# A change to a kernel

A Trainium2 kernel in raw Bass. Each change is traced through the code before it is run; then its result is given, and at the end why.

## The inputs

From the reference program:

~~~python
kernel_name = 'mk_gnn_preln_d1_gnn_r64_f679d0'
~~~

The reference program's inputs, by name, type and shape:

~~~text
x: float32 [100000, 128]
src: int32 [50000]
dst: int32 [50000]
edge_attr_16: float32 [50000, 16]
edge_type_2: int32 [50000]
L0_gnn_W1: float32 [146, 128]
L0_gnn_b1: float32 [128]
L0_gnn_W2: float32 [128, 128]
L0_gnn_b2: float32 [128]
L0_gnn_Ws: float32 [128, 128]
L0_gnn_bs: float32 [128]
L0_gnn_gamma: float32 [128]
L0_gnn_beta: float32 [128]
~~~

## The kernel

This version passes the check below. Parts that the changes do not touch are left out, as marked.

~~~python
from contextlib import ExitStack
import numpy as np
import concourse.bass as bass
from concourse import mybir
P = 128
D = 128
N = 100000
E = 50000
EF = 16
TYPES = 2
G = 4
BLK = G * P
EB = -(-E // BLK)
ET = EB * G
EP = EB * BLK
NB = -(-N // BLK)
NP = NB * BLK
PAIR = 2 * P
PAIRS = NP // PAIR
ROW = D + 4
DST = D
QL = 32
QH = -(-PAIRS // QL)
PAIR_BITS, QL_BITS = 8, 5
# ... lines 25 to 40 stand in the diff
        self.turn, self.slot = turn, slot
    @property
    def n(self):
        return self.turn * U + self.slot
    def back(self, k):
        return Step(self.turn + (self.slot - k) // U, (self.slot - k) % U)
    def use(self, ring):
# ... lines 48 to 67 stand in the diff
    ctx = ExitStack()
    with ctx:
        def sb(name, shape, dt=f32):
            return ctx.enter_context(nc.sbuf_tensor(name, shape, dt))
        def pb(name, shape, dt=f32):
            return ctx.enter_context(nc.psum_tensor(name, shape, dt))
        def sem(name):
            return ctx.enter_context(nc.semaphore(name))
        cst = sb("cst", [P, C_END])
        ident = cst[:, C_ID:C_ID + P]
        slot_of = cst[:, C_SLOT:C_SLOT + PAIR]
        tri = cst[:, C_TRI:C_TRI + P]
        w1_x = sb("w1_x", [D, D])
        w1_e = sb("w1_e", [TYPES + EF, D])
# ... lines 82 to 85 left out
        bs_bc = sb("bs_bc", [P, BLK])
        gamma_bc = sb("gamma_bc", [P, D])
        beta_bc = sb("beta_bc", [P, D])
        pick_rows = sb("pick_rows", [P, P], bf16)
        bs_parts = sb("bs_parts", [P, BLK], bf16)
        bs_hi = sb("bs_hi", [P, BLK], bf16)
        bs_rest = sb("bs_rest", [P, BLK])
        src_sb = sb("src_sb", [P, ET], i32)
        dst_sb = sb("dst_sb", [P, ET], i32)
        next_sb = sb("next_sb", [P, ET], i32)
        dst_f = sb("dst_f", [P, ET])
        next_f = sb("next_f", [P, ET])
        q_int = sb("q_int", [P, 2, ET], i32)
# ... lines 99 to 104 stand in the diff
        upto = sb("upto", [QH, QL])
        total = sb("total", [QH, 2])
        offset = sb("offset", [QH, 2])
        is_sorted = sb("is_sorted", [QH, 2])
        tab_f = sb("tab_f", [QH, QL, 2])
        tab_i = sb("tab_i", [QH, QL, 2], i32)
        table = sb("table", [1, QH * QL * 2], i32)
# ... lines 112 to 121 stand in the diff
        xn = sb("xn", [P, 2, G, D])
        hT = sb("hT", [D, 2, BLK])
# ... lines 124 to 149 stand in the diff
        s_x = [sem(f"x_loaded{i}") for i in range(U)]
        s_win = [sem(f"windows_loaded{i}") for i in range(R)]
        s_winx = [sem(f"extra_windows_loaded{i}") for i in range(4)]
        s_out = [sem(f"out_stored{i}") for i in range(R)]
        s_set = sem("setup_chain")
        s_passed = sem("waits_passed")
# ... lines 156 to 162 stand in the diff
        e_idx = sem("edge_indices")
        e_stats = sem("edge_stats")
        e_mom = sem("edge_moments")
# ... lines 166 to 182 stand in the diff
        n_sel = sem("node_sel")
        n_xb = sem("node_x_beta")
        n_u = sem("node_u")
        n_r = sem("node_r")
        n_stats2 = sem("node_stats2")
# ... lines 188 to 194 stand in the diff
        def extra_slot(s, q):
            return 2 * (s.slot % 2) + q
        def wait_ahead(eng, semaphore, value):
            eng.wait_ge(semaphore, value)
            eng.sem_inc(s_passed, 1)
        def load_table(eng, s):
            row = table[0:1, bass.ds(s.n * 4, 4)]
            _, v = nc.values_load_multi_w_load_instructions(
                row, engines=[eng.engine], min_val=0, max_val=EP,
                skip_runtime_bounds_check_because="the table's entries are at most EP by its construction")
            return v
        block = ctx.enter_context(nc.Block())
        @block.sync
        def _(sp):
            sp.dma_start(src_sb[:, :], src).then_inc(s_idx, 16)
# ... lines 210 to 215 stand in the diff
            sp.dma_start(w2_sb[:, :], w2).then_inc(s_w, 16)
            sp.dma_start(b1_col[:, :], b1).then_inc(s_w, 16)
            sp.dma_start(b2_bc[:, :], b2.partition_broadcast(P)).then_inc(s_w, 16)
            sp.dma_start(ws_sb[:, :], ws).then_inc(s_w, 16)
# ... lines 220 to 242 stand in the diff
            sp.wait_ge(s_tab, 16)
            sp.wait_ge(s_pad, 16)
            for i in range(R):
                sp.wait_ge(s_mst[i], 16 * len(range(i, EB, R)))
# ... lines 247 to 249 left out
            def node_step(s):
                if s.exists(NB):
# ... lines 252 to 266 stand in the diff
                        es = extra_slot(e, q)
                        with sp.If(v[2 * q + 1] > 0):
                            with sp.Fori(0, v[2 * q + 1]) as c:
                                sp.wait_ge(x_used[es], sp.snap(doubles[es]) + 1)
                                first = nc.s_assert_within(
                                    v[2 * q] + P + c * (2 * P), 0, EP,
                                    skip_runtime_bounds_check_because="windows past the first start before EP")
                                sp.dma_start(win_x[:, es, :, :],
# ... lines 275 to 286 stand in the diff
        def _(pool):
            nc.gpsimd.memset(pad_rows[:, :, :], -1.0).then_inc(s_fill, 1)
            pool.wait_ge(s_idx, 16)
            def edge_step(s):
                free = s.back(U)
                if free.exists(EB):
                    pool.wait_ge(e_norm, free.n + 1)
                nc.gpsimd.tensor_copy(idx[:, s.slot, :], src_sb[:, bass.ds(s.n * G, G)]).then_inc(e_idx, 1)
                wait_ahead(pool, e_idx, s.n + 1)
                for g in range(G):
                    pool.indirect_dma_start(
                        out=xg[:, s.slot, g, :], out_offset=None, in_=x,
                        in_offset=bass.IndirectOffsetOnAxis(ap=idx[:, s.slot, g:g + 1], axis=0),
                    ).then_inc(s_gather[s.slot], 16)
# ... lines 301 to 338 stand in the diff
                    if h.back(2).exists(NB):
                        act.wait_ge(n_u, h.back(2).n + 1)
# ... lines 341 to 358 stand in the diff
            def link(ins):
                chain[0] += 1
                ins.then_inc(s_set, 1)
                dve.wait_ge(s_set, chain[0])
            nc.vector.memset(msg[:, :, :, :], 0.0)
            link(nc.vector.memset(ones[:, :], 1.0))
            dve.wait_ge(s_w, 160)
            dve.wait_ge(s_cst, 16)
            nc.vector.tensor_copy(pick_rows[:, :], cst[:, C_ROWS:C_ROWS + P])
            link(nc.vector.tensor_copy(bs_hi[:, :], bs_bc[:, :]))
            nc.vector.tensor_copy(bs_parts[0:32, :], bs_hi[0:32, :])
            link(nc.vector.tensor_tensor(bs_rest[:, :], bs_bc[:, :], bs_hi[:, :], ALU.subtract))
            link(nc.vector.tensor_copy(bs_hi[:, :], bs_rest[:, :]))
            nc.vector.tensor_copy(bs_parts[32:64, :], bs_hi[32:64, :])
# ... lines 373 to 378 stand in the diff
                                    ALU.bitwise_and)
            nc.vector.tensor_copy(dst_f[:, :], dst_sb[:, :])
            link(nc.vector.tensor_copy(next_f[:, :], next_sb[:, :]))
            nc.vector.tensor_copy(q_f[:, :, :], q_int[:, :, :])
            link(nc.vector.tensor_tensor(next_f[:, :], next_f[:, :], dst_f[:, :], ALU.is_lt))
            nc.vector.tensor_reduce(falls[:, 0:1], next_f[:, :], axis=AX.X, op=ALU.add)
            nc.vector.tensor_reduce(falls[:, 1:2], next_f[:, :], axis=AX.X, op=ALU.add)
            for hot, k, n in ((hot_h, 0, QH), (hot_l, 1, QL)):
                last = nc.vector.tensor_tensor(hot[:, :, :], q_f[:, k, :].unsqueeze(2).to_broadcast([P, ET, n]),
                                               cst[:, C_QL:C_QL + n].unsqueeze(1).to_broadcast([P, ET, n]), ALU.is_equal)
            last.then_inc(s_hot, 1)
            def edge_step(s):
                if s.exists(EB):
                    dve.wait_ge(s_gather[s.slot], (s.turn + 1) * (16 * G))
                    for g in range(G):
                        last = nc.vector.bn_stats(stats[:, s.slot % 2, g, :], xg[:, s.slot, g, :])
                    last.then_inc(e_stats, 1)
# ... lines 396 to 422 stand in the diff
                        dve.wait_ge(s_mst[m.slot % R], m.use(R) * 16)
                    nc.vector.tensor_copy(msg[:, m.slot % R, :, DST], dst_f[:, bass.ds(m.n * G, G)])
# ... lines 425 to 439 stand in the diff
            link(nc.vector.tensor_scalar(tab_f[:, :, 1], count[:, :], total[:, 0:1], float(P - 1), ALU.max, ALU.add))
            link(nc.vector.tensor_copy(tab_i[:, :, :], tab_f[:, :, :]))
            nc.vector.tensor_scalar(tab_i[:, :, 1], tab_i[:, :, 1], 8, None, ALU.arith_shift_right).then_inc(s_tabi, 1)
            dve.wait_ge(s_tab, 16)
# ... lines 444 to 493 stand in the diff
                            with dve.Fori(0, v[2 * q + 1]):
                                done = dve.snap(doubles[es])
# ... lines 496 to 547 stand in the diff
                    if s.back(2).exists(EB):
                        pe.wait_ge(e_h, s.back(2).n + 1)
# ... lines 550 to 559 stand in the diff
                    pe.wait_ge(e_h, z.n + 1)
                    nc.tensor.matmul(ps_z[z.slot % 2][:, :], w1_x[:, :], hT[:, z.slot % 2, :], start=False, stop=True)\
                      .then_inc(e_z, 1)
                m = s.back(2)
                if m.exists(EB):
                    pe.wait_ge(e_t, m.n + 1)
                    if m.back(2).exists(EB):
                        pe.wait_ge(e_msg, m.back(2).n + 1)
                    for g in range(G):
                        last = nc.tensor.matmul(ps_m[m.slot % 2][:, g * D:(g + 1) * D],
# ... lines 570 to 577 stand in the diff
            for reg in doubles:
                pe.reg_mov(reg, 0)
            for i in range(4):
                pe.sem_inc(x_used[i], 1)
            def node_step(s):
                if s.exists(NB):
                    pe.wait_ge(n_norm, s.n + 1)
                    if s.back(2).exists(NB):
                        pe.wait_ge(n_h, s.back(2).n + 1)
                    else:
                        pe.wait_ge(e_h, EB)
                    for g in range(G):
                        last = nc.tensor.transpose(ps_t[s.slot % 2][:, g * P:(g + 1) * P], xn[:, s.slot % 2, g, :], ident)
                    last.then_inc(n_tr, 1)
                u = s.back(1)
                if u.exists(NB):
                    v = load_table(pe, u)
                    ps_u = ps_m[u.slot % 2]
                    if u.back(2).exists(NB):
                        pe.wait_ge(n_r, u.back(2).n + 1)
                    else:
                        pe.wait_ge(e_msg, EB)
# ... lines 600 to 604 left out
                    for q in range(2):
                        es = extra_slot(u, q)
                        with pe.If(v[2 * q + 1] > 0):
                            with pe.Fori(0, v[2 * q + 1]) as c:
                                pe.wait_ge(x_sel[es], pe.snap(doubles[es]) + 1)
                                for w in range(2):
                                    for k in range(2):
                                        g = 2 * q + k
                                        last = nc.tensor.matmul(ps_u[:, g * D:(g + 1) * D],
                                                                sel_x[:, es, w, k * P:(k + 1) * P], win_x[:, es, w, 0:D],
                                                                start=False, stop=False)
                                last.then_inc(x_used[es], 1)
                                pe.reg_add(doubles[es], doubles[es], 1)
                    pe.wait_ge(n_sel, u.n + 1)
                    for q in range(2):
                        for k in range(2):
                            g = 2 * q + k
                            last = nc.tensor.matmul(ps_u[:, g * D:(g + 1) * D], sel[:, u.slot % 2, q, k * P:(k + 1) * P],
                                                    win[:, u.slot % R, q, 0:D], start=False, stop=(g == G - 1))
                    last.then_inc(n_u, 1)
            run_blocks(pe, NB, 1, node_step)
def kernel(x, src, dst, edge_attr_16, edge_type_2, L0_gnn_W1, L0_gnn_b1, L0_gnn_W2, L0_gnn_b2, L0_gnn_Ws, L0_gnn_bs,
# ... lines 627 to 629 left out
    def padded(a, rows, fill=0):
        a = np.asarray(a)
        whole = np.full((rows,) + a.shape[1:], fill, a.dtype)
# ... lines 633 to 639 stand in the diff
    consts[:, C_SLOT:C_SLOT + PAIR] = np.arange(PAIR).reshape(P, 2).T.reshape(1, PAIR)
    consts[:, C_BASE:C_BASE + PAIRS] = -np.arange(0, NP, PAIR)
# ... lines 642 to 652 stand in the diff
    arrays = {f"in_{k}": np.ascontiguousarray(a) for k, a in arrays.items()}
    nc = bacc.Bacc("TRN2", target_bir_lowering=False, num_devices=1)
    args = [nc.dram_tensor(k, a.shape, mybir.dt.from_np(a.dtype), kind="ExternalInput").ap() for k, a in arrays.items()]
    out = nc.dram_tensor("out", (NP, D), mybir.dt.float32, kind="ExternalOutput").ap()
    build(nc, *args, out)
    result = run_bass_kernel_spmd(nc, [arrays], core_ids=[0])
    return result.results[0]["out"][:N]
~~~

## The check

Each version is built for the chip and then run in the instruction-level simulator with its race detector on. The run must end, and the outputs must be finite and agree with the reference within bounds. A version can fail by a data race, a semaphore race, a deadlock, NaN or inf, wrong values, a read of memory that it has not written, or a refusal by the build. The simulator fills memory that was never written with NaN and refuses most reads of bytes that still belong to an earlier tile.

## Change 1, to the kernel above

~~~diff
--- before.py
+++ after.py
@@ -25,16 +25,19 @@
 EPS = 1e-5
 U = 8
 R = 4
-PEEL = 1
+DVE_TILES = 3
 C_ID = 0
 C_SLOT = C_ID + P
 C_BASE = C_SLOT + PAIR
 C_QL = C_BASE + PAIRS
 C_TRI = C_QL + QL
 C_ROWS = C_TRI + P
-C_TYPE = C_ROWS + P
-C_EPS = C_TYPE + 1
-C_END = C_EPS + 1
+C_EPS = C_ROWS + P
+C_DIAG = C_EPS + 1
+C_FOLD = C_DIAG + G * QL
+C_END = C_FOLD + QH
+SEG = ET // G
+assert NB == 2 * EB and SEG <= P and G * QH <= P
 assert 1 << PAIR_BITS == PAIR and 1 << QL_BITS == QL and QH <= P
 class Step:
     def __init__(self, turn, slot):
@@ -48,20 +51,21 @@
         return self.turn * (U // ring) + self.slot // ring
     def exists(self, total):
         return not isinstance(self.turn, int) or 0 <= self.n < total
-def run_blocks(eng, total, lag, step):
+def run_blocks(eng, total, lag, step, peel=1):
     turns = total // U
-    for n in range(PEEL * U):
+    for n in range(peel * U):
         step(Step(n // U, n % U))
-    with eng.Fori(PEEL, turns) as turn:
+    with eng.Fori(peel, turns) as turn:
         for slot in range(U):
             step(Step(turn, slot))
     for n in range(turns * U, total + lag):
         step(Step(n // U, n % U))
-def build(nc, x, src, dst, dst_next, type_rows, ef_rows, w1, b1, w2, b2, ws, bs, gamma, beta, consts, out):
+def build(nc, x, src, dst, dst_next, types, ef_rows, w1, b1, w2, b2, ws, bs, gamma, beta, consts, out):
     f32, bf16, i32 = mybir.dt.float32, mybir.dt.bfloat16, mybir.dt.int32
     ALU, ACT = mybir.AluOpType, mybir.ActivationFunctionType
     AX = mybir.AxisListType
     messages = nc.dram_tensor("messages", (EP + 2 * P, ROW), f32, kind="Internal").ap()
+    hot_types = nc.dram_tensor("hot_types", (TYPES, ET, P), f32, kind="Internal").ap()
     msg_store = messages[0:EP, :].rearrange("(p b g) r -> b p g r", p=P, g=G)
     x_rows = x.rearrange("(b q p k) d -> b p q (k d)", q=2, p=P, k=2)
     out_rows = out.rearrange("(b q p k) d -> b p q (k d)", q=2, p=P, k=2)
@@ -99,6 +103,10 @@
         q_f = sb("q_f", [P, 2, ET])
         hot_h = sb("hot_h", [P, ET, QH], bf16)
         hot_l = sb("hot_l", [P, ET, QL], bf16)
+        type_sb = sb("type_sb", [P, ET], i32)
+        type_hot = sb("type_hot", [P, TYPES, ET])
+        type_turned = sb("type_turned", [SEG, TYPES, G * P])
+        counts = sb("counts", [G * QH, G * QL])
         falls = sb("falls", [P, 2])
         ones = sb("ones", [P, P])
         count = sb("count", [QH, QL])
@@ -112,10 +120,15 @@
         pad_rows = sb("pad_rows", [P, 2, ROW])
         xg = sb("xg", [P, U, G, D])
         idx = sb("idx", [P, U, G], i32)
-        ty = sb("ty", [TYPES, R, BLK], i32)
         ez = sb("ez", [TYPES + EF, R, BLK])
         msg = sb("msg", [P, R, G, ROW])
         stats = sb("stats", [P, 2, G, 6])
+        shift = sb("shift", [P, 2, G])
+        x_stats = sb("x_stats", [P, 2, 2 * G, 6])
+        x_moments = sb("x_moments", [P, 2, 2 * G, 2])
+        x_mv = sb("x_mv", [P, NB * G, 2])
+        x_rstd = sb("x_rstd", [P, NB * G])
+        x_shift = sb("x_shift", [P, NB * G])
         moments = sb("moments", [P, R, G, 2])
         std = sb("std", [P, R, G])
         rstd = sb("rstd", [P, 2, G])
@@ -124,26 +137,31 @@
         tT = sb("tT", [D, 2, BLK])
         xb = sb("xb", [P, U, G, D])
         win = sb("win", [P, R, 2, ROW])
+        rel = sb("rel", [P, R, 2])
         sel = sb("sel", [P, 2, 2, PAIR])
         win_x = sb("win_x", [P, 4, 2, ROW])
         sel_x = sb("sel_x", [P, 4, 2, PAIR])
-        r = sb("r", [P, R, G, D])
+        r = sb("r", [P, U, G, D])
         stats2 = sb("stats2", [P, 2, G, 6])
         moments2 = sb("moments2", [P, R, G, 2])
         std2 = sb("std2", [P, R, G])
-        rstd2 = sb("rstd2", [P, 2, G])
+        rstd2 = sb("rstd2", [P, R, G])
+        shift2 = sb("shift2", [P, R, G])
         y = sb("y", [P, R, G, D])
         ps_t = [pb(f"ps_t{i}", [D, BLK]) for i in range(2)]
         ps_z = [pb(f"ps_z{i}", [D, BLK]) for i in range(2)]
         ps_m = [pb(f"ps_m{i}", [P, BLK]) for i in range(2)]
         ps_q = pb("ps_q", [QH, BLK])
+        ps_h = pb("ps_h", [G * QH, G * QL])
         s_idx = sem("src_loaded")
         s_lists = sem("dst_loaded")
         s_cst = sem("consts_loaded")
         s_w = sem("weights_loaded")
         s_gather = [sem(f"gathered{i}") for i in range(U)]
         s_ez = [sem(f"edge_feats_loaded{i}") for i in range(R)]
-        s_ty = [sem(f"types_loaded{i}") for i in range(R)]
+        s_types = sem("types_list_loaded")
+        s_turned = sem("types_turned_stored")
+        s_xa = [sem(f"x_loaded_for_stats{i}") for i in range(U)]
         s_mst = [sem(f"messages_stored{i}") for i in range(R)]
         s_pad = sem("pad_rows_stored")
         s_tab = sem("table_ready")
@@ -156,7 +174,13 @@
         s_fill = sem("fills_done")
         s_bias = sem("bias_parts_ready")
         s_hot = sem("one_hots_ready")
+        s_thot = sem("types_hot")
+        s_ttr = sem("types_transposed")
+        s_tcp = sem("types_turned")
         s_hist = sem("histogram_ready")
+        s_folded = sem("histogram_masked")
+        s_xstd = sem("x_std_ready")
+        s_xnorm = sem("x_rstd_and_shift_ready")
         s_tot = sem("totals_ready")
         s_off = sem("offsets_ready")
         s_tabi = sem("table_computed")
@@ -166,17 +190,16 @@
         e_std = sem("edge_std")
         e_rstd = sem("edge_rstd")
         e_norm = sem("edge_normed")
-        e_type = sem("edge_types_hot")
+        x_st = sem("x_block_stats")
+        x_mo = sem("x_block_moments")
+        x_kept = sem("x_block_moments_kept")
+        e_rinv = sem("edge_inverse_std")
         e_tr = sem("edge_transposed")
         e_h = sem("edge_hT")
         e_z = sem("edge_z")
         e_t = sem("edge_tT")
         e_m = sem("edge_m")
         e_msg = sem("edge_msg")
-        n_stats = sem("node_stats")
-        n_mom = sem("node_moments")
-        n_std = sem("node_std")
-        n_rstd = sem("node_rstd")
         n_norm = sem("node_normed")
         n_tr = sem("node_transposed")
         n_h = sem("node_hT")
@@ -188,7 +211,10 @@
         n_mom2 = sem("node_moments2")
         n_std2 = sem("node_std2")
         n_rstd2 = sem("node_rstd2")
-        n_cen = sem("node_centred")
+        n_fac2 = sem("node_rstd2_shift2")
+        n_ln = [sem(f"node_normalised{i}") for i in range(2)]
+        n_gam = sem("node_times_gamma")
+        n_rel = sem("node_rel")
         n_y = sem("node_y")
         x_sel = [sem(f"extra_sel{i}") for i in range(4)]
         x_used = [sem(f"extra_used{i}") for i in range(4)]
@@ -210,6 +236,7 @@
             sp.dma_start(dst_sb[:, :], dst).then_inc(s_lists, 16)
             sp.dma_start(next_sb[:, :], dst_next).then_inc(s_lists, 16)
             sp.dma_start(cst[:, :], consts).then_inc(s_cst, 16)
+            sp.dma_start(type_sb[:, :], types).then_inc(s_types, 16)
             sp.dma_start(w1_x[:, :], w1[0:D, :]).then_inc(s_w, 16)
             sp.dma_start(w1_e[0:TYPES, :], w1[D + EF:D + EF + TYPES, :]).then_inc(s_w, 16)
             sp.dma_start(w1_e[TYPES:TYPES + EF, :], w1[D:D + EF, :]).then_inc(s_w, 16)
@@ -220,23 +247,38 @@
             sp.dma_start(bs_bc[:, :], bs.partition_broadcast(P)).then_inc(s_w, 16)
             sp.dma_start(gamma_bc[:, :], gamma.partition_broadcast(P)).then_inc(s_w, 16)
             sp.dma_start(beta_bc[:, :], beta.partition_broadcast(P)).then_inc(s_w, 16)
+            sp.wait_ge(s_tcp, 1)
+            for k in range(TYPES):
+                sp.dma_start(hot_types[k].rearrange("(c t) p -> t c p", c=G),
+                             type_turned[:, k, :].rearrange("t (c p) -> t c p", c=G)).then_inc(s_turned, 16)
+            sp.wait_ge(s_turned, 16 * TYPES)
+            def load_x(ring, slot, n):
+                sp.dma_start(xb[:, slot, :, :].rearrange("p (q k) d -> p q (k d)", q=2),
+                             x_rows[bass.ds(n, 1), :, :, :].rearrange("a p q f -> (a p) q f")).then_inc(ring[slot], 16)
             def edge_step(s):
                 if s.exists(EB):
                     if s.back(R).exists(EB):
                         sp.wait_ge(e_z, s.back(R).n + 1)
-                    sp.dma_start(ty[:, s.slot % R, :], type_rows[bass.ds(s.n, 1), :, :].rearrange("a t e -> (a t) e"))\
-                      .then_inc(s_ty[s.slot % R], 16)
+                    sp.dma_start(ez[0:TYPES, s.slot % R, :].rearrange("k (t p) -> k t p", t=G),
+                                 hot_types[:, bass.ds(s.n * G, G), :]).then_inc(s_ez[s.slot % R], 16)
                     sp.dma_start(ez[TYPES:, s.slot % R, :], ef_rows[bass.ds(s.n, 1), :, :].rearrange("a t e -> (a t) e"))\
                       .then_inc(s_ez[s.slot % R], 16)
-                m = s.back(3)
+                    if s.back(R).exists(EB):
+                        sp.wait_ge(x_mo, s.back(R).n + 1)
+                    for i in range(2):
+                        load_x(s_xa, (2 * s.slot + i) % U, s.n * 2 + i)
+                m = s.back(6)
                 if m.exists(EB):
                     sp.wait_ge(e_msg, m.n + 1)
                     sp.dma_start(msg_store[bass.ds(m.n, 1), :, :, :].rearrange("a p g r -> (a p) g r"),
                                  msg[:, m.slot % R, :, :]).then_inc(s_mst[m.slot % R], 16)
-            run_blocks(sp, EB, 3, edge_step)
+            run_blocks(sp, EB, 6, edge_step)
             sp.wait_ge(s_fill, 1)
             sp.dma_start(messages[EP:EP + 2 * P, :].rearrange("(p k) r -> p k r", k=2), pad_rows[:, :, :])\
               .then_inc(s_pad, 16)
+            sp.wait_ge(x_mo, EB)
+            for n in range(U):
+                load_x(s_x, n, n)
             sp.wait_ge(s_tabi, 1)
             sp.dma_start(table[:, :].rearrange("o (a b) -> o a b", a=QH), tab_i[:, :, :].rearrange("a b c -> a (b c)"))\
               .then_inc(s_tab, 16)
@@ -252,15 +294,14 @@
                     free = s.back(U)
                     if free.exists(NB):
                         sp.wait_ge(n_y, free.n + 1)
-                    sp.dma_start(xb[:, s.slot, :, :].rearrange("p (q k) d -> p q (k d)", q=2),
-                                 x_rows[bass.ds(s.n, 1), :, :, :].rearrange("a p q f -> (a p) q f")).then_inc(s_x[s.slot], 16)
+                        load_x(s_x, s.slot, s.n)
                     v = load_table(sp, s)
                     if s.back(R).exists(NB):
                         sp.wait_ge(n_u, s.back(R).n + 1)
                     for q in range(2):
                         sp.dma_start(win[:, s.slot % R, q, :], messages[bass.ds(v[2 * q], P), :])\
                           .then_inc(s_win[s.slot % R], 16)
-                e = s.back(3)
+                e = s.back(2)
                 if e.exists(NB):
                     v = load_table(sp, e)
                     for q in range(2):
@@ -275,12 +316,12 @@
                                              messages[bass.ds(first, 2 * P), :]
                                              .rearrange("(k p) r -> p k r", k=2)).then_inc(s_winx[es], 16)
                                 sp.reg_add(doubles[es], doubles[es], 1)
-                o = s.back(6)
+                o = s.back(8)
                 if o.exists(NB):
                     sp.wait_ge(n_y, o.n + 1)
                     sp.dma_start(out_rows[bass.ds(o.n, 1), :, :, :].rearrange("a p q f -> (a p) q f"),
                                  y[:, o.slot % R, :, :].rearrange("p (q k) d -> p q (k d)", q=2)).then_inc(s_out[o.slot % R], 16)
-            run_blocks(sp, NB, 6, node_step)
+            run_blocks(sp, NB, 8, node_step)
             for i in range(R):
                 sp.wait_ge(s_out[i], 16 * len(range(i, NB, R)))
         @block.gpsimd
@@ -301,38 +342,77 @@
             run_blocks(pool, EB, 0, edge_step)
             pool.wait_ge(s_w, 160)
             def node_step(s):
-                pool.wait_ge(n_norm, s.n + 1)
-                nc.gpsimd.tensor_tensor(xb[:, s.slot, :, :], xb[:, s.slot, :, :],
-                                        beta_bc[:, :].unsqueeze(1).to_broadcast([P, G, D]), ALU.add).then_inc(n_xb, 1)
-            run_blocks(pool, NB, 0, node_step)
+                if s.exists(NB):
+                    pool.wait_ge(s_win[s.slot % R], (s.use(R) + 1) * 32)
+                    if s.back(R).exists(NB):
+                        pool.wait_ge(n_sel, s.back(R).n + 1)
+                    nc.gpsimd.tensor_tensor(rel[:, s.slot % R, :], win[:, s.slot % R, :, DST],
+                                            cst[:, bass.ds(s.n * 2 + C_BASE, 2)], ALU.add).then_inc(n_rel, 1)
+                b = s.back(1)
+                if b.exists(NB):
+                    pool.wait_ge(n_norm, b.n + 1)
+                    nc.gpsimd.tensor_tensor(xb[:, b.slot, :, :], xb[:, b.slot, :, :],
+                                            beta_bc[:, :].unsqueeze(1).to_broadcast([P, G, D]), ALU.add)\
+                      .then_inc(n_xb, 1)
+                o = s.back(5)
+                if o.exists(NB):
+                    for sem_ in n_ln:
+                        pool.wait_ge(sem_, o.n + 1)
+                    nc.gpsimd.tensor_tensor(r[:, o.slot, :, :], r[:, o.slot, :, :],
+                                            gamma_bc[:, :].unsqueeze(1).to_broadcast([P, G, D]), ALU.mult)\
+                      .then_inc(n_gam, 1)
+            run_blocks(pool, NB, 5, node_step)
         @block.scalar
         def _(act):
             act.wait_ge(s_w, 160)
             act.wait_ge(s_cst, 16)
             def standard_deviation(to, of):
                 return nc.scalar.activation(to, of, ACT.Sqrt, bias=cst[:, C_EPS:C_EPS + 1])
+            def normalise(to, of, scale, shift_):
+                return nc.scalar.activation(to, of, ACT.Identity, bias=shift_, scale=scale)
             def edge_step(s):
                 if s.exists(EB):
                     act.wait_ge(e_mom, s.n + 1)
+                    if s.back(R).exists(EB):
+                        act.wait_ge(e_rstd, s.back(R).n + 1)
                     standard_deviation(std[:, s.slot % R, :], moments[:, s.slot % R, :, 1]).then_inc(e_std, 1)
-                h = s.back(1)
+                n = s.back(1)
+                if n.exists(EB):
+                    act.wait_ge(e_rstd, n.n + 1)
+                    if n.back(2).exists(EB):
+                        act.wait_ge(e_tr, n.back(2).n + 1)
+                    for g in range(G):
+                        last = normalise(xn[:, n.slot % 2, g, :], xg[:, n.slot, g, :], rstd[:, n.slot % 2, g:g + 1],
+                                         shift[:, n.slot % 2, g:g + 1])
+                    last.then_inc(e_norm, 1)
+                h = s.back(2)
                 if h.exists(EB):
                     act.wait_ge(e_tr, h.n + 1)
                     if h.back(2).exists(EB):
                         act.wait_ge(e_z, h.back(2).n + 1)
                     nc.scalar.activation(hT[:, h.slot % 2, :], ps_t[h.slot % 2][:, :], ACT.Relu).then_inc(e_h, 1)
-                z = s.back(2)
+                z = s.back(3)
                 if z.exists(EB):
                     act.wait_ge(e_z, z.n + 1)
                     if z.back(2).exists(EB):
                         act.wait_ge(e_m, z.back(2).n + 1)
                     nc.scalar.activation(tT[:, z.slot % 2, :], ps_z[z.slot % 2][:, :], ACT.Relu, bias=b1_col[:, 0:1])\
                       .then_inc(e_t, 1)
-            run_blocks(act, EB, 2, edge_step)
+            run_blocks(act, EB, 3, edge_step)
+            act.wait_ge(x_kept, EB)
+            standard_deviation(x_rstd[:, :], x_mv[:, :, 1]).then_inc(s_xstd, 1)
+            act.wait_ge(s_xnorm, 1)
             def node_step(s):
                 if s.exists(NB):
-                    act.wait_ge(n_mom, s.n + 1)
-                    standard_deviation(std[:, s.slot % R, :], moments[:, s.slot % R, :, 1]).then_inc(n_std, 1)
+                    act.wait_ge(s_x[s.slot], (s.turn + 1) * 16)
+                    if s.back(2).exists(NB):
+                        act.wait_ge(n_tr, s.back(2).n + 1)
+                    else:
+                        act.wait_ge(e_tr, EB)
+                    for g in range(G):
+                        last = normalise(xn[:, s.slot % 2, g, :], xb[:, s.slot, g, :], x_rstd[:, bass.ds(s.n * G + g, 1)],
+                                         x_shift[:, bass.ds(s.n * G + g, 1)])
+                    last.then_inc(n_norm, 1)
                 h = s.back(1)
                 if h.exists(NB):
                     act.wait_ge(n_tr, h.n + 1)
@@ -341,18 +421,27 @@
                     else:
                         act.wait_ge(e_z, EB)
                     nc.scalar.activation(hT[:, h.slot % 2, :], ps_t[h.slot % 2][:, :], ACT.Relu).then_inc(n_h, 1)
+                u = s.back(2)
+                if u.exists(NB):
+                    act.wait_ge(n_u, u.n + 1)
+                    if u.back(U).exists(NB):
+                        act.wait_ge(n_y, u.back(U).n + 1)
+                    nc.scalar.activation(r[:, u.slot, :, :].rearrange("p g d -> p (g d)"), ps_m[u.slot % 2][:, :],
+                                         ACT.Relu).then_inc(n_r, 1)
                 f = s.back(3)
                 if f.exists(NB):
                     act.wait_ge(n_mom2, f.n + 1)
+                    if f.back(R).exists(NB):
+                        act.wait_ge(n_rstd2, f.back(R).n + 1)
                     standard_deviation(std2[:, f.slot % R, :], moments2[:, f.slot % R, :, 1]).then_inc(n_std2, 1)
-                u = s.back(2)
-                if u.exists(NB):
-                    act.wait_ge(n_u, u.n + 1)
-                    if u.back(R).exists(NB):
-                        act.wait_ge(n_y, u.back(R).n + 1)
-                    nc.scalar.activation(r[:, u.slot % R, :, :].rearrange("p g d -> p (g d)"), ps_m[u.slot % 2][:, :],
-                                         ACT.Relu).then_inc(n_r, 1)
-            run_blocks(act, NB, 3, node_step)
+                o = s.back(4)
+                if o.exists(NB):
+                    act.wait_ge(n_fac2, o.n + 1)
+                    for g in range(DVE_TILES, G):
+                        last = normalise(r[:, o.slot, g, :], r[:, o.slot, g, :], rstd2[:, o.slot % R, g:g + 1],
+                                         shift2[:, o.slot % R, g:g + 1])
+                    last.then_inc(n_ln[1], 1)
+            run_blocks(act, NB, 4, node_step, peel=2)
         @block.vector
         def _(dve):
             chain = [0]
@@ -373,6 +462,14 @@
             link(nc.vector.tensor_tensor(bs_rest[:, :], bs_rest[:, :], bs_hi[:, :], ALU.subtract))
             nc.vector.tensor_copy(bs_parts[64:96, :], bs_rest[64:96, :])
             nc.vector.tensor_copy(bs_parts[96:128, :], bs_rest[96:128, :]).then_inc(s_bias, 1)
+            dve.wait_ge(s_types, 16)
+            for k in range(TYPES):
+                last = nc.vector.tensor_scalar(type_hot[:, k, :], type_sb[:, :], float(k), None, ALU.is_equal)
+            last.then_inc(s_thot, 1)
+            dve.wait_ge(s_ttr, 1)
+            for k in range(TYPES):
+                last = nc.vector.tensor_copy(type_turned[:, k, :], ps_z[k][0:SEG, :])
+            last.then_inc(s_tcp, 1)
             dve.wait_ge(s_lists, 32)
             nc.vector.tensor_scalar(q_int[:, 0, :], dst_sb[:, :], PAIR_BITS + QL_BITS, None, ALU.arith_shift_right)
             nc.vector.tensor_scalar(q_int[:, 1, :], dst_sb[:, :], PAIR_BITS, QL - 1, ALU.arith_shift_right,
@@ -396,27 +493,26 @@
                 n = s.back(1)
                 if n.exists(EB):
                     if n.back(2).exists(EB):
-                        dve.wait_ge(e_tr, n.back(2).n + 1)
+                        dve.wait_ge(e_norm, n.back(2).n + 1)
                     dve.wait_ge(e_std, n.n + 1)
-                    nc.vector.reciprocal(rstd[:, n.slot % 2, :], std[:, n.slot % R, :]).then_inc(e_rstd, 1)
+                    nc.vector.reciprocal(rstd[:, n.slot % 2, :], std[:, n.slot % R, :]).then_inc(e_rinv, 1)
                 if s.exists(EB):
                     wait_ahead(dve, e_stats, s.n + 1)
                     for g in range(G):
                         last = nc.vector.bn_aggr(moments[:, s.slot % R, g, :], stats[:, s.slot % 2, g, :])
                     last.then_inc(e_mom, 1)
                 if n.exists(EB):
-                    dve.wait_ge(e_rstd, n.n + 1)
-                    for g in range(G):
-                        last = nc.vector.tensor_scalar(xn[:, n.slot % 2, g, :], xg[:, n.slot, g, :],
-                                                       moments[:, n.slot % R, g, 0:1], rstd[:, n.slot % 2, g:g + 1],
-                                                       ALU.subtract, ALU.mult)
-                    last.then_inc(e_norm, 1)
-                    dve.wait_ge(s_ty[n.slot % R], (n.use(R) + 1) * 16)
-                    if n.back(R).exists(EB):
-                        dve.wait_ge(e_z, n.back(R).n + 1)
-                    nc.vector.tensor_scalar(ez[0:TYPES, n.slot % R, :], ty[:, n.slot % R, :], type_id[:, 0:1], None,
-                                            ALU.is_equal).then_inc(e_type, 1)
-                m = s.back(4)
+                    dve.wait_ge(e_rinv, n.n + 1)
+                    nc.vector.scalar_tensor_tensor(shift[:, n.slot % 2, :], moments[:, n.slot % R, :, 0], -1.0,
+                                                   rstd[:, n.slot % 2, :], ALU.mult, ALU.mult).then_inc(e_rstd, 1)
+                if s.exists(EB):
+                    for i in range(2):
+                        slot = (2 * s.slot + i) % U
+                        dve.wait_ge(s_xa[slot], (s.turn * 2 + ((2 * s.slot + i) // U + 1)) * 16)
+                        for g in range(G):
+                            last = nc.vector.bn_stats(x_stats[:, s.slot % 2, i * G + g, :], xb[:, slot, g, :])
+                    last.then_inc(x_st, 1)
+                m = s.back(5)
                 if m.exists(EB):
                     dve.wait_ge(e_m, m.n + 1)
                     if m.back(R).exists(EB):
@@ -425,15 +521,33 @@
                     nc.vector.tensor_tensor(msg[:, m.slot % R, :, 0:D],
                                             ps_m[m.slot % 2][:, :].rearrange("p (g d) -> p g d", g=G),
                                             b2_bc[:, :].unsqueeze(1).to_broadcast([P, G, D]), ALU.add).then_inc(e_msg, 1)
-            type_id = cst[0:TYPES, C_TYPE:C_TYPE + 1]
-            run_blocks(dve, EB, 4, edge_step)
+                if s.exists(EB):
+                    wait_ahead(dve, x_st, s.n + 1)
+                    for g in range(2 * G):
+                        last = nc.vector.bn_aggr(x_moments[:, s.slot % 2, g, :], x_stats[:, s.slot % 2, g, :])
+                    last.then_inc(x_mo, 1)
+                k = s.back(1)
+                if k.exists(EB):
+                    dve.wait_ge(x_mo, k.n + 1)
+                    nc.vector.tensor_copy(x_mv[:, bass.ds(k.n * 2 * G, 2 * G), :], x_moments[:, k.slot % 2, :, :])\
+                      .then_inc(x_kept, 1)
+            run_blocks(dve, EB, 5, edge_step)
+            dve.wait_ge(x_kept, EB)
+            dve.wait_ge(s_xstd, 1)
+            link(nc.vector.reciprocal(x_rstd[:, :], x_rstd[:, :]))
+            nc.vector.scalar_tensor_tensor(x_shift[:, :], x_mv[:, :, 0], -1.0, x_rstd[:, :], ALU.mult, ALU.mult)\
+              .then_inc(s_xnorm, 1)
             dve.wait_ge(s_hist, 1)
-            nc.vector.tensor_copy(count[:, :], ps_q[:, 0:QL])
-            link(nc.vector.tensor_scalar(is_sorted[:, :], ps_q[:, QL:QL + 2], 1.0, None, ALU.is_equal))
+            nc.vector.tensor_tensor(counts[:, :], ps_h[:, :], cst[0:G * QH, C_DIAG:C_DIAG + G * QL], ALU.mult)\
+              .then_inc(s_folded, 1)
+            dve.wait_ge(s_hist, 2)
+            nc.vector.tensor_reduce(count[:, :], ps_q[:, 0:G * QL].rearrange("a (t b) -> a b t", t=G), axis=AX.X,
+                                    op=ALU.add)
+            link(nc.vector.tensor_scalar(is_sorted[:, :], ps_q[:, G * QL:G * QL + 2], 1.0, None, ALU.is_equal))
             link(nc.vector.tensor_tensor_scan(upto[:, :], ones[0:QH, 0:QL], count[:, :], 0.0, ALU.mult, ALU.add))
             nc.vector.tensor_copy(total[:, :], upto[:, QL - 1:QL].to_broadcast([QH, 2])).then_inc(s_tot, 1)
             dve.wait_ge(s_off, 1)
-            link(nc.vector.tensor_copy(offset[:, :], ps_q[:, QL + 2:QL + 4]))
+            link(nc.vector.tensor_copy(offset[:, :], ps_q[:, G * QL + 2:G * QL + 4]))
             link(nc.vector.tensor_tensor(upto[:, :], upto[:, :], count[:, :], ALU.subtract))
             nc.vector.tensor_scalar(tab_f[:, :, 0], upto[:, :], offset[:, 0:1], is_sorted[:, 0:1], ALU.add, ALU.mult)
             link(nc.vector.tensor_scalar(total[:, :], is_sorted[:, :], -float(EP), float(EP), ALU.mult, ALU.add))
@@ -444,50 +558,41 @@
             doubles = [dve.alloc_register(f"dve_doubles{i}") for i in range(4)]
             for reg in doubles:
                 dve.reg_mov(reg, 0)
-            def select(s, q, to, window):
+            def select_extra(s, q, to, window):
                 return nc.vector.tensor_scalar(to, slot_of, window[:, DST:DST + 1],
                                                cst[:, bass.ds(s.n * 2 + C_BASE + q, 1)], ALU.subtract, ALU.is_equal)
             def node_step(s):
-                if s.exists(NB):
-                    dve.wait_ge(s_x[s.slot], (s.turn + 1) * 16)
-                    for g in range(G):
-                        last = nc.vector.bn_stats(stats[:, s.slot % 2, g, :], xb[:, s.slot, g, :])
-                    last.then_inc(n_stats, 1)
-                n = s.back(1)
-                if n.exists(NB):
-                    if n.back(2).exists(NB):
-                        dve.wait_ge(n_tr, n.back(2).n + 1)
-                    else:
-                        dve.wait_ge(e_tr, EB)
-                    dve.wait_ge(n_std, n.n + 1)
-                    nc.vector.reciprocal(rstd[:, n.slot % 2, :], std[:, n.slot % R, :]).then_inc(n_rstd, 1)
-                if s.exists(NB):
-                    wait_ahead(dve, n_stats, s.n + 1)
-                    for g in range(G):
-                        last = nc.vector.bn_aggr(moments[:, s.slot % R, g, :], stats[:, s.slot % 2, g, :])
-                    last.then_inc(n_mom, 1)
-                if n.exists(NB):
-                    dve.wait_ge(n_rstd, n.n + 1)
-                    for g in range(G):
-                        last = nc.vector.tensor_scalar(xn[:, n.slot % 2, g, :], xb[:, n.slot, g, :],
-                                                       moments[:, n.slot % R, g, 0:1], rstd[:, n.slot % 2, g:g + 1],
-                                                       ALU.subtract, ALU.mult)
-                    last.then_inc(n_norm, 1)
                 f = s.back(3)
                 if f.exists(NB):
                     dve.wait_ge(n_r, f.n + 1)
                     for g in range(G):
-                        last = nc.vector.bn_stats(stats2[:, f.slot % 2, g, :], r[:, f.slot % R, g, :])
+                        last = nc.vector.bn_stats(stats2[:, f.slot % 2, g, :], r[:, f.slot, g, :])
                     last.then_inc(n_stats2, 1)
-                w = s.back(2)
+                o = s.back(4)
+                if o.exists(NB):
+                    dve.wait_ge(n_std2, o.n + 1)
+                    if o.back(R).exists(NB):
+                        dve.wait_ge(n_gam, o.back(R).n + 1)
+                    nc.vector.reciprocal(rstd2[:, o.slot % R, :], std2[:, o.slot % R, :]).then_inc(n_rstd2, 1)
+                if f.exists(NB):
+                    wait_ahead(dve, n_stats2, f.n + 1)
+                    for g in range(G):
+                        last = nc.vector.bn_aggr(moments2[:, f.slot % R, g, :], stats2[:, f.slot % 2, g, :])
+                    last.then_inc(n_mom2, 1)
+                if o.exists(NB):
+                    dve.wait_ge(n_rstd2, o.n + 1)
+                    nc.vector.scalar_tensor_tensor(shift2[:, o.slot % R, :], moments2[:, o.slot % R, :, 0], -1.0,
+                                                   rstd2[:, o.slot % R, :], ALU.mult, ALU.mult).then_inc(n_fac2, 1)
+                w = s.back(1)
                 if w.exists(NB):
-                    v = load_table(dve, w)
-                    dve.wait_ge(s_win[w.slot % R], (w.use(R) + 1) * 32)
+                    dve.wait_ge(n_rel, w.n + 1)
                     if w.back(2).exists(NB):
                         dve.wait_ge(n_u, w.back(2).n + 1)
                     for q in range(2):
-                        last = select(w, q, sel[:, w.slot % 2, q, :], win[:, w.slot % R, q, :])
+                        last = nc.vector.tensor_scalar(sel[:, w.slot % 2, q, :], slot_of, rel[:, w.slot % R, q:q + 1],
+                                                       None, ALU.is_equal)
                     last.then_inc(n_sel, 1)
+                    v = load_table(dve, w)
                     for q in range(2):
                         es = extra_slot(w, q)
                         with dve.If(v[2 * q + 1] > 0):
@@ -496,52 +601,36 @@
                                 dve.wait_ge(s_winx[es], (done + 1) * 16)
                                 dve.wait_ge(x_used[es], done + 1)
                                 for i in range(2):
-                                    last = select(w, q, sel_x[:, es, i, :], win_x[:, es, i, :])
+                                    last = select_extra(w, q, sel_x[:, es, i, :], win_x[:, es, i, :])
                                 last.then_inc(x_sel[es], 1)
                                 dve.reg_add(doubles[es], doubles[es], 1)
-                if f.exists(NB):
-                    wait_ahead(dve, n_stats2, f.n + 1)
-                    for g in range(G):
-                        last = nc.vector.bn_aggr(moments2[:, f.slot % R, g, :], stats2[:, f.slot % 2, g, :])
-                    last.then_inc(n_mom2, 1)
-                o = s.back(4)
                 if o.exists(NB):
-                    if o.back(2).exists(NB):
-                        dve.wait_ge(n_y, o.back(2).n + 1)
-                    dve.wait_ge(n_std2, o.n + 1)
-                    nc.vector.reciprocal(rstd2[:, o.slot % 2, :], std2[:, o.slot % R, :]).then_inc(n_rstd2, 1)
-                    for g in range(G):
-                        last = nc.vector.scalar_tensor_tensor(r[:, o.slot % R, g, :], r[:, o.slot % R, g, :],
-                                                              moments2[:, o.slot % R, g, 0:1], gamma_bc[:, :],
-                                                              ALU.subtract, ALU.mult)
-                    last.then_inc(n_cen, 1)
-                    dve.wait_ge(n_xb, o.n + 1)
-                    if o.back(R).exists(NB):
-                        dve.wait_ge(s_out[o.slot % R], o.use(R) * 16)
-                    dve.wait_ge(n_rstd2, o.n + 1)
-                    dve.wait_ge(n_cen, o.n + 1)
-                    for g in range(G):
-                        last = nc.vector.scalar_tensor_tensor(y[:, o.slot % R, g, :], r[:, o.slot % R, g, :],
-                                                              rstd2[:, o.slot % 2, g:g + 1], xb[:, o.slot, g, :], ALU.mult, ALU.add)
-                    last.then_inc(n_y, 1)
-            run_blocks(dve, NB, 4, node_step)
+                    dve.wait_ge(n_fac2, o.n + 1)
+                    for g in range(DVE_TILES):
+                        last = nc.vector.tensor_scalar(r[:, o.slot, g, :], r[:, o.slot, g, :],
+                                                       rstd2[:, o.slot % R, g:g + 1], shift2[:, o.slot % R, g:g + 1],
+                                                       ALU.mult, ALU.add)
+                    last.then_inc(n_ln[0], 1)
+                y_ = s.back(6)
+                if y_.exists(NB):
+                    dve.wait_ge(n_gam, y_.n + 1)
+                    dve.wait_ge(n_xb, y_.n + 1)
+                    if y_.back(R).exists(NB):
+                        dve.wait_ge(s_out[y_.slot % R], y_.use(R) * 16)
+                    nc.vector.tensor_tensor(y[:, y_.slot % R, :, :], r[:, y_.slot, :, :], xb[:, y_.slot, :, :], ALU.add)\
+                      .then_inc(n_y, 1)
+            run_blocks(dve, NB, 6, node_step)
         @block.tensor
         def _(pe):
+            pe.wait_ge(s_cst, 16)
+            pe.wait_ge(s_thot, 1)
+            for k in range(TYPES):
+                for c in range(G):
+                    last = nc.tensor.transpose(ps_z[k][0:SEG, c * P:(c + 1) * P], type_hot[:, k, c * SEG:(c + 1) * SEG],
+                                               ident)
+            last.then_inc(s_ttr, 1)
+            pe.wait_ge(s_w, 160)
             pe.wait_ge(s_hot, 1)
-            HU = 4
-            hist = ps_q[:, 0:QL]
-            for t in range(HU):
-                nc.tensor.matmul(hist, hot_h[:, t, :], hot_l[:, t, :], start=(t == 0), stop=False)
-            with pe.Fori(1, ET // HU - 1) as i:
-                for t in range(HU):
-                    nc.tensor.matmul(hist, hot_h[:, bass.ds(i * HU + t, 1), :].rearrange("p a b -> p (a b)"),
-                                     hot_l[:, bass.ds(i * HU + t, 1), :].rearrange("p a b -> p (a b)"),
-                                     start=False, stop=False)
-            for t in range(ET - HU, ET):
-                nc.tensor.matmul(hist, hot_h[:, t, :], hot_l[:, t, :], start=False, stop=(t == ET - 1))
-            nc.tensor.matmul(ps_q[:, QL:QL + 2], ones[:, 0:QH], falls[:, :], start=True, stop=True).then_inc(s_hist, 1)
-            pe.wait_ge(s_w, 160)
-            pe.wait_ge(s_cst, 16)
             def edge_step(s):
                 if s.exists(EB):
                     pe.wait_ge(e_norm, s.n + 1)
@@ -550,10 +639,13 @@
                     for g in range(G):
                         last = nc.tensor.transpose(ps_t[s.slot % 2][:, g * P:(g + 1) * P], xn[:, s.slot % 2, g, :], ident)
                     last.then_inc(e_tr, 1)
+                    whole = isinstance(s.turn, int)
+                    nc.tensor.matmul(ps_h[:, :], hot_h[:, bass.ds(s.n * G, G), :].rearrange("p t a -> p (t a)"),
+                                     hot_l[:, bass.ds(s.n * G, G), :].rearrange("p t a -> p (t a)"),
+                                     start=(whole and s.n == 0), stop=(whole and s.n == EB - 1))
                 z = s.back(1)
                 if z.exists(EB):
-                    pe.wait_ge(e_type, z.n + 1)
-                    pe.wait_ge(s_ez[z.slot % R], (z.use(R) + 1) * 16)
+                    pe.wait_ge(s_ez[z.slot % R], (z.use(R) + 1) * 32)
                     if z.back(2).exists(EB):
                         pe.wait_ge(e_t, z.back(2).n + 1)
                     nc.tensor.matmul(ps_z[z.slot % 2][:, :], w1_e[:, :], ez[:, z.slot % R, :], start=True, stop=False)
@@ -570,8 +662,13 @@
                                                 tT[:, m.slot % 2, g * P:(g + 1) * P], w2_sb[:, :], start=True, stop=True)
                     last.then_inc(e_m, 1)
             run_blocks(pe, EB, 2, edge_step)
+            nc.tensor.matmul(ps_q[:, G * QL:G * QL + 2], ones[:, 0:QH], falls[:, :], start=True, stop=True)\
+              .then_inc(s_hist, 1)
+            pe.wait_ge(s_folded, 1)
+            nc.tensor.matmul(ps_q[:, 0:G * QL], cst[0:G * QH, C_FOLD:C_FOLD + QH], counts[:, :], start=True, stop=True)\
+              .then_inc(s_hist, 1)
             pe.wait_ge(s_tot, 1)
-            nc.tensor.matmul(ps_q[:, QL + 2:QL + 4], tri[0:QH, 0:QH], total[:, :], start=True, stop=True).then_inc(s_off, 1)
+            nc.tensor.matmul(ps_q[:, G * QL + 2:G * QL + 4], tri[0:QH, 0:QH], total[:, :], start=True, stop=True).then_inc(s_off, 1)
             pe.wait_ge(s_bias, 1)
             pe.wait_ge(s_tab, 16)
             doubles = [pe.alloc_register(f"pe_doubles{i}") for i in range(4)]
@@ -633,7 +730,6 @@
         whole[:len(a)] = a
         return whole
     dst_all = padded(dst, EP + 1, -1)
-    types = padded(edge_type_2, EP).reshape(P, EB, G).transpose(1, 2, 0).reshape(EB, 1, BLK)
     feats = padded(edge_attr_16, EP).reshape(P, EB, G, EF).transpose(1, 3, 2, 0).reshape(EB, EF, BLK)
     consts = np.zeros((P, C_END), np.float32)
     consts[:, C_ID:C_ID + P] = np.eye(P)
@@ -642,11 +738,12 @@
     consts[:, C_QL:C_QL + QL] = np.arange(QL)
     consts[:, C_TRI:C_TRI + P] = np.triu(np.ones((P, P)), 1)
     consts[[0, 32, 64], C_ROWS:C_ROWS + P] = 1.0
-    consts[:, C_TYPE] = np.arange(P)
     consts[:, C_EPS] = EPS
+    consts[:G * QH, C_DIAG:C_DIAG + G * QL] = np.kron(np.eye(G), np.ones((QH, QL)))
+    consts[:G * QH, C_FOLD:C_FOLD + QH] = np.tile(np.eye(QH), (G, 1))
     arrays = {
         "x": padded(x, NP), "src": padded(src, EP).reshape(P, ET), "dst": dst_all[:EP].reshape(P, ET),
-        "dst_next": dst_all[1:].reshape(P, ET), "types": np.repeat(types, TYPES, axis=1), "feats": feats,
+        "dst_next": dst_all[1:].reshape(P, ET), "types": padded(edge_type_2, EP).reshape(P, ET), "feats": feats,
         "w1": L0_gnn_W1, "b1": np.asarray(L0_gnn_b1).reshape(D, 1), "w2": L0_gnn_W2, "b2": L0_gnn_b2, "ws": L0_gnn_Ws,
         "bs": np.tile(np.asarray(L0_gnn_bs), G), "gamma": L0_gnn_gamma, "beta": L0_gnn_beta, "consts": consts,
     }
~~~

### Trace

1. The hunks in order.
 - Constants: PEEL and C_TYPE go; DVE_TILES, C_DIAG, C_FOLD and SEG come, with an assert.
 - `run_blocks`: gains `peel`. DRAM `hot_types` is new.
 - SBUF: type_sb, type_hot, type_turned, counts, shift, x_stats, x_moments, x_mv, x_rstd, x_shift, rel and shift2 are new; `r` grows to U slots, rstd2 to R.
 - PSUM: `ps_h`. Semaphores: s_types, s_turned, s_xa, s_thot, s_ttr, s_tcp, x_*, n_ln, n_gam, n_rel and others.
 - SP: stores the turned types, loads types into `ez` by DMA, loads x once for statistics and again for nodes, changes its lags (6, 8, 2).
 - Pool: rel, beta, gamma. ACT: all first normalising, one tile of the last. DVE: type one-hots, x statistics, the rest.
 - PE: type transposes; the histogram moves into the edge loop; fold matmul.
 - Host: consts and `types`.

2. Sizes. EB=98, ET=392, EP=50176, NB=196, PAIRS=392, QH=13, SEG=98. The assert holds: 196=2·98, 98≤128, 52≤128. C_EPS=1064, C_DIAG=1065, C_FOLD=1193, C_END=1206. PSUM: the seven old tensors fill 2 KiB each, so `ps_h` (512 B) starts in the eighth bank.
 SBUF bytes per partition: hot_l 25088, hot_h 10192, and xg, xb, r at 16384 each. With four unseen tensors taken as w2, b1, b2 and ws (about 1540 B), the sum is about 200400 against about 208 KiB. The margin is about 12 KiB, so space is not the fault.

3. Types. `type_hot[:, k, c*98:(c+1)*98]` transposes into `ps_z[k][0:98, c*128..]`, giving type_turned[t,k,c·128+p]. The store `"(c t) p -> t c p"` puts it at row c·98+t. The block read `hot_types[:, ds(n*G, G), :]` yields column g·128+p, the layout of feats. Could PE overwrite ps_z while DVE copies it? The first z matmul waits `s_ez >= 32`; that DMA is issued after `s_turned >= 32`, itself after s_tcp. Ordered. The wait value 32 matches two DMAs per use, and the next use is held by e_z(n-4).

4. Edge x statistics. Block n fills xb slots 2n and 2n+1 mod 8. For s.slot=5, turn=3, i=0: x block 58, slot 2, use 58//8=7; the wait is (3·2+(10//8+1))·16=128, the eighth load. Right. Refill waits `x_mo` of n-4, raised after bn_aggr, which follows `wait_ahead(dve, x_st, ...)`. For the last step n=97, blocks 194 and 195 arrive; x_mv index n·8+i·4+g equals block·G+g, as ACT later reads. Is x_moments slot k%2 overwritten before its copy? Copy k sits in step k+1, and aggr k+2 follows on the same queue after a completed x_st wait. Closed.

5. Edge factors. `rstd` waits e_norm(n-2), so ACT has read rstd and shift. `shift` reads rstd after e_rinv, and the mean after e_std(n), which ACT raises only after e_mom(n). `std` is rewritten after e_rstd(n-4). Identity gives x·rstd − mean·rstd, the same normalisation. Pool refills xg only after e_norm(n-8).

6. Edge deadlock? At step s DVE needs e_norm(s-3), e_std(s-1), s_xa(s), e_m(s-5), s_mst(s-9). ACT supplies e_norm(s-3) in its step s-2, whose tT(s-5) needs PE step s-4. PE step s-4 needs e_norm(s-4) and e_h(s-5), from ACT step s-3. SP step s needs e_z(s-4), x_mo(s-4) and, from the previous step, e_msg(s-7), which DVE gave in step s-2. No cycle. The store of s-9 is issued in SP step s-3.

7. Negative counts in symbolic steps? DVE edge has m=back(5), then back(4): turn 1, slot 0 gives m.n=3, use(4)=0, so the wait is for 0 and passes. Node y_ at turn 1: y_.n=2, use 0, likewise. ACT's u.back(U) would reach −2 at turn 1, but `peel=2` keeps turn 1 in integers. Other double steps reach back at most 8.

8. Histogram. Only n=0 starts and only n=97 stops, in a bank of its own, so no other start clears its bits; the Trainium skill's PSUM page gives the whole bank, on the quadrants the matmul writes, as what a start clears. Output is [4·13, 4·32]; C_DIAG keeps equal t, and C_FOLD sums rows t·13+a to a. The reduction over t gives [13,32]. DVE reads ps_h after s_hist 1, raised by a later PE matmul; the skill's TensorE page states matmuls complete in program order. PE writes ps_q again only after s_folded, and again only after s_tot. No bank is shared in time.

9. Between the loops. SP reloads xb after `x_mo >= EB`. ACT waits x_kept before sqrt, DVE waits s_xstd, then ACT waits s_xnorm. s_x stands at 16 per slot for turn 0, and later loads come only after n_y(s-8); waits are (turn+1)·16. Consistent.

10. rel. Pool reads cst without waiting s_cst. Is it ordered? Its s_win DMA follows SP's s_tab wait, which follows s_tabi from DVE, which waited `s_cst, 16`. Closed transitively. Value: dst + (−base) equals the slot, as before; −1 padding never matches. rel reuse waits n_sel(s-4); win reuse waits n_u(s-4), behind n_sel and n_rel.

11. Node r. ACT writes slot u after n_y(u-8). DVE statistics follow n_r; DVE scales tiles 0–2 and ACT tile 3, both after n_fac2; Pool waits both n_ln, then DVE waits n_gam and n_xb. rstd2 and shift2 reuse waits n_gam(o-4). moments2 is rewritten after n_std2(o-4) and the older shift2. Beta is added to xb after n_norm, the last other reader before y.

12. Node deadlock? DVE step s extras for w=s-1 need SP step s+1, which needs n_y(s-7), given in DVE step s-1, and n_u(s-3), from PE step s-2 with n_sel(s-3) of DVE step s-2. n_gam(s-6) needs Pool step s-1: s_win(s-1), n_norm(s-2), n_ln(s-6), all from step s-2 or earlier of DVE and ACT, or SP step s-1. ACT step s needs n_mom2(s-3) and n_fac2(s-4), which precede the n_rel wait in DVE step s. The tails: lags 8, 5, 4, 6 reach block 195. It drains.

13. Operands. Pool touches SBUF only. The ACT scale and bias are fp32 [P,1] slices with register offsets; DVE already used such a pointer scalar, and the ScalarE page allows per-partition pointers, though the Trainium skill does not say about register offsets there. That is the residual build risk.

14. Forecast. The riskiest new access is the in-place, three-engine reuse of r; `act.wait_ge(n_y, u.back(U).n + 1)` and Pool's two n_ln waits close it. No fault was followed to a failure; a pass is expected.

Verdict before the run: it passes the check (chance of passing: 85 in 100).

### Result

The version passed the check.

## Why change 1 passed

A near version deadlocked:

~~~text
DeadlockException: Deadlock detected!
simulate(): machine quiescent with 13 timeline(s) still parked — deadlock:
  Core 0: DVE waits for SP, SP waits for DVE.
  The program has branches, so an instruction said to be still to come may never run.
  Core 0: DVE is stuck at I-4329 (BNStats, kernel.py:513): x_loaded_for_stats0 (Sem118) is 16 and must be >= 32. SP I-93 (DMACopy, kernel.py:256) would add 16, but comes 3 instructions after I-88, where SP is stuck; 3 more instructions would add to it.
[cut]
~~~

From that version to this one:

~~~diff
--- before.py
+++ after.py
@@ -268,10 +268,10 @@
                     for i in range(2):
                         load_x(s_xa, (2 * s.slot + i) % U, s.n * 2 + i)
-                m = s.back(3)
+                m = s.back(6)
                 if m.exists(EB):
                     sp.wait_ge(e_msg, m.n + 1)
                     sp.dma_start(msg_store[bass.ds(m.n, 1), :, :, :].rearrange("a p g r -> (a p) g r"),
                                  msg[:, m.slot % R, :, :]).then_inc(s_mst[m.slot % R], 16)
-            run_blocks(sp, EB, 3, edge_step)
+            run_blocks(sp, EB, 6, edge_step)
             sp.wait_ge(s_fill, 1)
             sp.dma_start(messages[EP:EP + 2 * P, :].rearrange("(p k) r -> p k r", k=2), pad_rows[:, :, :])\
~~~

The near version broke in the SP edge loop. Change 1 makes DVE step s wait on `s_xa`, and SP step s issues those loads before its store, which waits on `e_msg`. DVE now produces message s-5 in step s (`m = s.back(5)`), after the `s_xa` wait of the same step.

The rule comes from the code: a wait on SP's in-order stream must not need a DVE output that comes behind DVE's wait for a load that SP issues later. With `m = s.back(6)`, SP step s waits for message s-6, which DVE gives in step s-1, and the loads for step s-1 have already been issued. SP step 6 waits for message 0 from DVE step 5.

The near version had `s.back(3)`. SP step 3 then waits for message 0, due in DVE step 5. DVE stops in step 4: `(s.turn * 2 + ((2 * s.slot + i) // U + 1)) * 16` gives 32 for x block 8 in slot 0, as the message says (`x_loaded_for_stats0` is 16, must be >= 32). SP's load for it, I-93, stands behind I-88. That is the `e_msg` wait: the message has SP waiting for DVE, and the only other DVE semaphore on the way, `x_mo` for block 0, was raised in DVE step 0. The kernel before change 1 also had `back(3)`, but its DVE edge loop awaited no SP load of x, and it made message s-3 in step s+1, where the only SP loads it awaited were the types of block s, issued in SP step s before the store.

The trace in hindsight. The forecast was right. Step 6 decided it: it names "e_msg(s-7), which DVE gave in step s-2", and that recounts, since SP step s-1 stores message s-7 and DVE step s-2 makes it. It did not run the first trips or ask how small the store's lag could be, which is where the near version broke (SP step 3 against DVE steps 4 and 5). Step 2 rests in part on four left-out tensors; its sum recounts to about 200400 bytes. The pass settles step 13's doubt for the build and the simulator: register-offset scale and bias slices on ACT were accepted. It says nothing of the chip.

To carry over. When a change adds loads that a consumer awaits to a queue that also waits on that consumer's later output, number the steps: the output awaited before the next load must not need a load that the queue issues later.
